# A change to a kernel

A Trainium2 kernel in raw Bass. Each change is traced through the code before it is run; then its result is given, and at the end why.

## The inputs

The reference program's inputs, by name, type and shape:

~~~text
x: float32 [8, 256, 512]
ctx_2048: float32 [8, 256, 512]
L0_attn_qkv_w: float32 [1536, 512]
L0_attn_qkv_b: float32 [1536]
L0_attn_gate_w: float32 [512, 512]
L0_attn_gate_b: float32 [512]
L0_attn_proj_w: float32 [512, 512]
L0_attn_proj_b: float32 [512]
L0_attn_norm_w: float32 [512]
L0_xattn_Wq: float32 [1024, 512]
L0_xattn_Wk: float32 [512, 128]
L0_xattn_Wv: float32 [512, 128]
L0_xattn_Wsk: float32 [512, 128]
L0_xattn_Wsv: float32 [512, 128]
L0_xattn_Wo: float32 [512, 512]
L0_ffn_base_w: float32 [512, 512]
L0_ffn_base_b: float32 [512]
L0_ffn_router_w: float32 [8, 512]
L0_ffn_router_b: float32 [8]
L0_ffn_lora_A: float32 [8, 512, 16]
L0_ffn_lora_B: float32 [8, 16, 512]
~~~

## The kernel

This version passes the check below. Parts that the changes do not touch are left out, as marked.

~~~python
from contextlib import ExitStack
import numpy as np
import concourse.bass as bass
from concourse import mybir
F32 = mybir.dt.float32
BF16 = mybir.dt.bfloat16
ALU = mybir.AluOpType
ACT = mybir.ActivationFunctionType
AX = mybir.AxisListType
P = 128
S = 32
NB, N, C = 8, 256, 512
T = N // P
KT = C // P
HA, DA = 16, 32
HT = P // DA
TOK = P // HA
GRP = P // TOK
HB, KVB, DB = 32, 8, 16
G = HB // KVB
WIN = 64
QB = N // S
# ... lines 23 to 29 stand in the diff
def constants():
    f = {}
    f["eye"] = np.eye(P)
    f["ones"] = np.ones((P, P))
    f["ramp"] = np.broadcast_to(np.arange(E, 0, -1.0), (P, E))
    f["neghalf"] = np.full((P, 2), -0.5)
    f["halfm"] = np.tile(np.kron(np.eye(2), np.ones((DB, 1))), (4, 1))
# ... lines 37 to 39 left out
    sel = np.zeros((HT, S, HT, P))
# ... lines 41 to 48 left out
    tokhot, other = np.zeros((HT, S, P)), np.zeros((HT, S, 4, P))
# ... lines 50 to 54 left out
    b["rep"] = np.tile(np.tile(np.eye(S), (1, G)), (4, 1))
# ... lines 56 to 92 left out
    def pack(d):
        at, cols = {}, 0
        for name, a in d.items():
            at[name] = (cols, a.shape[1]); cols += a.shape[1]
        return at, np.concatenate(list(d.values()), axis=1).astype(np.float32)
    return pack(f), pack(b)
def program(nc, d, out):
    (f_at, f_arr), (b_at, b_arr) = constants()
    ctx = ExitStack()
    with ctx:
        def sb(name, shape, dt=F32):
            return ctx.enter_context(nc.sbuf_tensor(name, shape, dt))
# ... lines 105 to 115 left out
        class Chain:
# ... lines 117 to 121 left out
            def link(self, ins):
                self.k += 1
                ins.then_inc(self.s.sem, 1)
                self.eng.wait_ge(self.s.sem, self.s.per * self.b + self.k)
# ... lines 126 to 128 left out
        CB = b_at["maxp0"][0]
# ... lines 130 to 132 left out
        eye, ones, ramp, neghalf, halfm = fc("eye"), fc("ones"), fc("ramp"), fc("neghalf"), fc("halfm")
        eyeb, rep = bc("eye"), bc("rep")
        key = bc("key").rearrange("p (c n) -> p c n", c=2)
        tri = bc("tri").rearrange("p (b q) -> p b q", b=2)
        slopes = bc("slopes").rearrange("p (f n) -> p f n", f=2)
        places = bc("places").rearrange("p (c n) -> p c n", c=QB)
        side = bc("side").rearrange("p (j n) -> p j n", j=KB)
        sel = bc("sel").rearrange("p (c g) -> p c g", c=HT)
        tokhot, other = bc("tokhot"), bc("other")
        mask_nat = bc("mask_nat").rearrange("p (c n) -> p c n", c=2)
# ... lines 143 to 160 left out
        xq_t = sb("xq_t", [P, KT, N], BF16)
# ... lines 162 to 165 left out
        k8 = sb("k8", [P, T, S, HA])
        v8t = [nat[:, t, t, :].rearrange("p (j d) -> p j d", j=GRP) for t in range(T)]
        kv_bd = sb("kv_bd", [P, KT, P])
        p_a = sb("p_a", [P, HA, P])
        max_a = sb("max_a", [P, 2, HT, HT])
# ... lines 171 to 176 stand in the diff
        out_a = sb("out_a", [P, T, C])
        q8 = sb("q8", [P, T, S, HA])
        stats = sb("stats", [P, T, 6])
        mv_a = sb("mv_a", [P, T, 2])
        rs_a = sb("rs_a", [P, 5, T])
        x1 = sb("x1", [P, T, C])
        x1_t = sb("x1_t", [P, KT, N])
# ... lines 184 to 191 stand in the diff
        maxt_b = sb("maxt_b", [P, 2, QB, P], BF16)
        p_b = sb("p_b", [P, 2, 4, 4 * P])
        o_nat = sb("o_nat", [P, G * QB, S])
        rinv_b = sb("rinv_b", [P, G * QB])
        on_b = sb("on_b", [P, G * QB, S])
        o_fb = sb("o_fb", [P, G, N])
# ... lines 198 to 201 left out
        x2_t = sb("x2_t", [P, KT, N])
# ... lines 203 to 209 left out
        ps = ctx.enter_context(nc.psum_tensor("ps", [P, 8, 512], F32))
        bank = lambda k: ps[:, k, :]
        bankb = lambda k: ps[:, k, :].bitcast(BF16)
# ... lines 213 to 239 left out
        kept = Signal("kept", 0)
        pkept = Signal("pkept", 0)
# ... lines 242 to 261 left out
        m_parts = Signal("m_parts", 2)
        m_turn = Signal("m_turn", 2)
        m_here = Signal("m_here", 2)
        st_full = Signal("st_full", 8)
        pa_here = Signal("pa_here", 2)
        oa_full = Signal("oa_full", 2)
# ... lines 268 to 287 left out
        ct_here = Signal("ct_here", 2)
        k_full = Signal("k_full", 1)
        k_here = Signal("k_here", 4)
        v_full = Signal("v_full", 1)
        v_here = Signal("v_here", 1)
# ... lines 293 to 297 left out
        q_here = Signal("q_here", 2)
        sb_full = Signal("sb_full", 16)
        sb_max = Signal("sb_max", 16)
        mb_parts = Signal("mb_parts", 2)
        mb_turn = Signal("mb_turn", 2)
        mb_here = Signal("mb_here", 2)
# ... lines 304 to 332 left out
        out1 = Signal("out1", 1)
# ... lines 334 to 337 left out
        ch = {n: Chain("ch_" + n, k) for n, k in dict(a1=2, a2=6, a2o=6, a3=4, a4=3, b2=6, b3=2, b4=3, c1=15, c2=3).items()}
        block = ctx.enter_context(nc.Block())
        xv = d["x"].rearrange("b (t p) c -> b p t c", p=P)
        cv = d["ctx_2048"].rearrange("b (t p) c -> b p t c", p=P)
# ... lines 342 to 347 stand in the diff
            return (0, 2, 3)[w] if b < 2 else 0
        def run(eng, stages, early=None, late=None, mix=None):
            def step(i):
                if early and i == -1:
# ... lines 352 to 356 left out
                for lag, stage in stages:
                    if 0 <= i - lag < NB:
# ... lines 359 to 362 left out
        def _(sp):
            rows = lambda w, n, k: w[n * P:(n + k) * P, :].rearrange("(a p) c -> p a c", p=P)
# ... lines 365 to 367 left out
            for n in range(2):
                sp.dma_start(raw[n], rows(d["L0_attn_qkv_w"], 4 * n, 4)).then_inc(raw_in[n].sem, 16)
            x_load(0)
            for n in range(2):
                sp.dma_start(raw_v[n], rows(d["L0_attn_qkv_w"], 8 + 2 * n, 2)).then_inc(v_in.sem, 16)
            sp.dma_start(cf[:, :], d["const_f"]).then_inc(cf_in.sem, 16)
            sp.dma_start(cb[:, P:], d["const_b"][:, P:CB]).then_inc(cb_in.sem, 16)
            sp.dma_start(qkv_bias[:, :], row(d["L0_attn_qkv_b"]).to_broadcast([P, 3 * C])).then_inc(bias_in.sem, 16)
            for n in range(2):
# ... lines 377 to 382 stand in the diff
                (maxq_b[:, :, :, :, :].rearrange("p f i r s -> p (f i r s)"), d["const_b"][:, CB + P:]),
# ... lines 384 to 395 stand in the diff
                sp.dma_start(wk_raw[:, n * KT:(n + 1) * KT, :],
                             d["L0_xattn_" + w].rearrange("(k p) n -> p k n", p=P)).then_inc(mix_in.sem, 16)
            for n, w in enumerate(("Wsv", "Wv")):
                sp.dma_start(wkv[:, 2 + n, :, :], d["L0_xattn_" + w].rearrange("(k p) n -> p k n", p=P)).then_inc(wv_in.sem, 16)
            def late():
                sp.wait_ge(signed.sem, 4)
                sp.wait_ge(summed.sem, 4)
                for n in range(2):
                    sp.dma_start(raw_base[n], rows(d["L0_ffn_base_w"], 2 * n, 2)).then_inc(base_in.sem, 16)
                sp.dma_start(router_nat, d["L0_ffn_router_w"]).then_inc(rout_in.sem, 16)
            def mix():
                loads = []
                for k in range(KVB):
                    at = (k % 4) * S + (k // 4) * DB
# ... lines 410 to 416 left out
                for dst, src in loads:
                    sp.dma_start(dst, src).then_inc(late_in.sem, 16)
# ... lines 419 to 445 left out
        def _(pool):
# ... lines 447 to 460 left out
            def a1(b):
# ... lines 462 to 464 left out
                for t in range(T):
                    ins = pool.tensor_tensor(x_res[:, t, :], x_in[:, t, :], proj_bias[:, :], ALU.add)
# ... lines 467 to 481 left out
            def b4(b):
                vb_here(pool, b)
                pool.tensor_tensor(rs_b[:, 1, :], rs_b[:, 0, :], neghalf, ALU.pow).then_inc(rb_here.sem, 1)
            def c1(b):
                x2_turn(pool, b)
                for t in range(T):
                    ins = pool.tensor_tensor(z_c[:, t, :], x2[:, t, :], base_bias[:, :], ALU.add)
# ... lines 489 to 494 left out
        def _(act):
            act.dma_start(cb[:, 0:P], d["const_b"][:, 0:P]).then_inc(eye_in.sem, 16)
# ... lines 497 to 499 left out
            def turned_keep(n):
                act.wait_ge(turned.sem, n + 1)
                act.activation(qkv_sign[:, :, n * C:(n + 1) * C].rearrange("p k (j o) -> p k j o", j=4),
                               ps[:, 2 * n:2 * n + 2, :].bitcast(BF16).rearrange("p b (k j o) -> p (b k) j o", k=2, j=4),
                               ACT.Copy).then_inc(kept.sem, 1)
# ... lines 505 to 515 left out
            def base_keep(b, part):
# ... lines 517 to 519 left out
                if part == 0:
                    act.activation(rl[:, :, 0:E], ps[:, 4, 0:KT * E].rearrange("p (k e) -> p k e", e=E), ACT.Copy).then_inc(kept.sem, 1)
                act.activation(base_t[:, 2 * part:2 * part + 2, :], ps[:, 6:8, :], ACT.Copy).then_inc(kept.sem, 1)
            def b1_mix(b):
# ... lines 524 to 534 left out
            def a1(b):
                xq_turn(act, b)
                pr_full.before(act, b)
                act.activation(xq_t[:, :, :].rearrange("p k (t n) -> p t k n", t=T),
                               bankb(0).rearrange("p (t k n) -> p t k n", t=T, k=KT), ACT.Copy).then_inc(xq_here.sem, 1)
            def a1_state(b):
                kv_full(act, b)
                for s in range(HT):
                    ins = act.activation(kv_bd[s * S:(s + 1) * S, :, s * S:(s + 1) * S],
                                          bank(0)[s * S:(s + 1) * S, :].rearrange("p (k n) -> p k n", k=KT)[:, :, s * S:(s + 1) * S], ACT.Copy)
                ins.then_inc(kv_here.sem, 1)
            def a1_q(b):
                qt_turn(act, b)
                act.activation(q_t[:, :, :], bank(1).rearrange("p (k n) -> p k n", k=KT), ACT.Copy).then_inc(qt_here.sem, 1)
            def a1_v(b):
                vt_turn(act, b)
                for t in range(T):
                    act.activation(v8t[t].rearrange("p (c a) d -> p a c d", a=HT),
# ... lines 553 to 564 stand in the diff
                               accum_out=st_a[:, 3, t:t + 1]).then_inc(sq_here.sem, 1)
            def a3_t(b):
                oq_turn(act, b)
                act.activation(xq_t[:, :, :].rearrange("p k (t n) -> p t k n", t=T),
                               bankb(0).rearrange("p (t k n) -> p t k n", t=T, k=KT), ACT.Copy).then_inc(oq_here.sem, 1)
            def norm_apply(z, rs, row, dst, t):
                return act.activation(dst[:, t, :], z[:, t, :], ACT.Identity, scale=rs[:, row + 1, t:t + 1], bias=rs[:, row + 2, t:t + 1])
            def a4(b, t):
                    sa_here(act, b)
                    x2_here.before(act, b)
                    norm_apply(out_a, rs_a, 2, x1, t).then_inc(x1_here.sem, 1)
# ... lines 576 to 583 left out
            def b1_x1(b, t):
                    x1_turn(act, b, t + 1)
                    act.activation(x1_t[:, :, t * P:(t + 1) * P], bank(6 + t).rearrange("p (k n) -> p k n", k=KT),
                                   ACT.Copy).then_inc(x1t_here.sem, 1)
            def b1_c(b, t):
                    c_turn(act, b, t + 1)
                    act.activation(c_t[:, :, t * P:(t + 1) * P], bank(6 + t).rearrange("p (k n) -> p k n", k=KT),
                                   ACT.Copy).then_inc(ct_here.sem, 1)
            def b1_kc(b):
                kc_full(act, b)
                k_here.before(act, b)
                act.activation(kc_b[:, :], bank(0)[:, 0:N], ACT.Copy).then_inc(kc_here.sem, 1)
            def b1_k(b, src):
                if src:
# ... lines 598 to 603 stand in the diff
                    act.activation(k_b[:, half, :, src, :],
                                   (kc_b[:, :], bank(6)[:, 0:N])[src].rearrange("p (c k) -> p c k", c=QB), ACT.Copy,
                                   scale=halfm[:, half:half + 1]).then_inc(k_here.sem, 1)
            def b1_v(b):
                v_full(act, b)
                act.activation(v_b[:, :, :, 0:DB], bank(7).rearrange("p (j g d) -> p j g d", j=KB, g=KVB), ACT.Copy).then_inc(v_here.sem, 1)
            def b1_qc(b, n):
                qc_full(act, b, n + 1)
                q_here.before(act, b)
                act.activation(qc_b[:, n, :], bank(0), ACT.Copy).then_inc(qc_here.sem, 1)
            def b2(b, half):
                mb_turn(act, b, half + 1)
                act.activation(maxt_b[:, half, :, :], bankb(4).rearrange("p (i n) -> p i n", i=QB), ACT.Copy).then_inc(mb_here.sem, 1)
            def b3(b, m):
# ... lines 618 to 624 left out
                act.activation(p_b[:, j % 2, :, 0:cols], ps[:, 4:8, 0:cols], ACT.Exp, scale=DB ** -0.5).then_inc(pb_here.sem, 1)
            def c1_x2(b, t):
                    x2_turn(act, b, t + 1)
                    act.activation(x2_t[:, :, t * P:(t + 1) * P], bank(1).rearrange("p (k n) -> p k n", k=KT),
                                   ACT.Copy).then_inc(x2t_here.sem, 1)
            def c1(b):
                lg_here(act, b)
                act.activation(g_c[:, 2, :, :], g_c[:, 1, :, :], ACT.Exp).then_inc(ex_here.sem, 1)
            def c2(b):
                gm_turn(act, b)
                act.activation(gm_t[:, :, :], bank(1)[:, 0:2 * P].rearrange("p (t n) -> p t n", t=T), ACT.Copy).then_inc(gmt_here.sem, 1)
            of = lambda f, n: lambda b: f(b, n)
            of = lambda f, *n: lambda b: f(b, *n)
            run(act, [(C_, of(b3, 2)), (C_, of(b3, 3)), (C_, of(b3, 4)), (C_, of(b3, 5)), (C_, of(b3, 6)), (C_, of(b3, 7)), (B, of(b1_k, 0)),
                      (B, of(b1_qc, 1)), (A, a1_q), (A, a1_state), (A, a1_v), (A, of(a2_m, 0)), (A, of(a2_x, 0)), (A, of(base_keep, 0)), (A, of(base_keep, 1)), (A, b1_mix),
                      (C_, of(b4_x2, 0)), (C_, of(b4_x2, 1)), (B, of(a4, 0)), (B, of(a4, 1)), (B, of(b1_x1, 0)), (B, of(b1_x1, 1)),
                      (A, of(a3_sq, 0)), (B, b1_v), (A, of(a2_m, 1)), (B, of(b1_k, 1)), (A, of(a2_x, 1)), (A, of(b1_c, 0)), (A, of(b1_c, 1)),
                      (A, of(a3_sq, 1)), (C_, of(c1_x2, 0)), (C_, of(c1_x2, 1)), (C_, c1), (A, of(b1_qc, 0)), (A, b1_kc), (A, a3_t),
                      (C_, c2), (B, of(b2, 0)), (NEXT, a1), (B, of(b2, 1)), (B, of(b3, 0)), (B, of(b3, 1)), (C_, c2_y)], early, late)
        @block.tensor
        def _(pe):
            pe.wait_ge(eye_in.sem, 16)
            def sign_turn(n):
                for k in range(KT):
                    for j in range(4):
                        mm = pe.transpose(bankb(2 * n + k // 2)[:, (k % 2) * C + j * P:(k % 2) * C + (j + 1) * P],
                                          sgn[n % 2][:, j, k * P:(k + 1) * P], eyeb)
# ... lines 652 to 656 left out
            pe.wait_ge(kept.sem, 1)
            def early():
# ... lines 659 to 662 left out
                pe.matmul(bank(1)[:, 0:4], ones, abs_sums[:, 0:4], start=True, stop=True).then_inc(total.sem, 1)
                pe.wait_ge(cb_in.sem, 16)
            def late():
                pe.wait_ge(signed.sem, 6)
                sign_turn(3)
# ... lines 668 to 674 stand in the diff
                if not (isinstance(b, int) and b == 0):
                    return
                if part == 0:
# ... lines 678 to 683 stand in the diff
                else:
                    pe.wait_ge(kept.sem, 5)
                for k in (2 * part, 2 * part + 1):
                    for j in range(4):
                        mm = pe.transpose(bank(6 + k % 2)[:, j * P:(j + 1) * P], raw_base[j // 2][:, j % 2, k * P:(k + 1) * P], eye)
                mm.then_inc(turned.sem, 1)
            def keep_on(b, alone, n):
                if isinstance(b, int) and b == alone:
                    for _ in range(n):
                        pe.matmul(bank(0 if alone else 5), eyeb, bc("sel"), start=True, stop=True)
# ... lines 694 to 700 left out
            def a1_qkv(b, t, which=range(3)):
                for w in which:
                    n = 3 * t + w
                    if isinstance(b, int) and b == 0:
                        pe.wait_ge(kept.sem, min(n, 2) + 1)
# ... lines 706 to 732 left out
            def a1_state(b):
# ... lines 734 to 739 left out
            def a1_v(b, t):
                if t == 0:
                    qt_here(pe, b)
                    kv_here(pe, b)
                    if not (isinstance(b, int) and b < 2):
                        ob_read(pe, b - 2)
                keep_on(b, 0, 4)
                t8_here(pe, b, 3 * t + 3)
                carried(pe, "pe")
                for j in range(GRP):
                    c, a = j // HT, j % HT
                    mm = pe.transpose(bank(a)[:, (t * 4 + c) * DA:(t * 4 + c + 1) * DA],
                                      v8[a * S:(a + 1) * S, c * TOK:(c + 1) * TOK, :].rearrange("p n h -> p (n h)"),
# ... lines 753 to 781 stand in the diff
                    for c in quarters:
# ... lines 783 to 804 stand in the diff
                        for f in range(KT):
                            mm = pe.matmul(bank(2)[:, f * P:(f + 1) * P], q_t[:, f, :], kv_bd[:, f, :], start=True, stop=True)
                        mm.then_inc(rec_full.sem, 1)
            def a3_t(b):
                keep_on(b, 0, 8)
                o_round(pe, b)
                kc_here(pe, b)
                for t in range(T):
                    for k in range(KT):
                        mm = pe.transpose(bankb(0)[:, t * C + k * P:t * C + (k + 1) * P], xq[:, t, k * P:(k + 1) * P], eyeb)
# ... lines 815 to 837 left out
            def b1_c(b, t):
                if t == 0:
                    if isinstance(b, int) and b == 0:
                        pe.wait_ge(pkept.sem, 1)
                        pe.wait_ge(kept.sem, 6)
# ... lines 843 to 848 left out
            def b1_qc(b, n, ks):
# ... lines 850 to 870 left out
            def b1_q(b, n, ks):
# ... lines 872 to 880 left out
            def b1_k(b):
# ... lines 882 to 885 left out
            def b1_v(b, js):
                if isinstance(b, int) and b == 0:
                    pe.wait_ge(wv_in.sem, 32)
                x1t_here(pe, b)
                for j in js:
                    for k in range(KT):
                        for n in range(4):
                            c, src = n // 2, n % 2
                            at = 2 * S * j + S * c
                            mm = pe.matmul(bank(7)[n * S:(n + 1) * S, j * P:(j + 1) * P], (c_t, x1_t)[src][:, k, at:at + S],
                                           wkv[:, 2 + src, k, :], start=(k == 0), stop=(k == KT - 1))
                if KB - 1 in js:
# ... lines 898 to 936 stand in the diff
                for i in range(QB):
                    mm = pe.transpose(bankb(4)[:, i * P:(i + 1) * P], maxq_b[:, half, i, :, :].rearrange("p r s -> p (r s)"), eyeb)
                mm.then_inc(mb_turn.sem, 1)
            def b3_s(b, m):
                half, j = m // KB, m % KB
                keep_on(b, NB - 1, 4)
                if m == 0:
                    mb_here(pe, b)
                    sb_max(pe, b)
# ... lines 946 to 951 left out
                for r in range(4):
                    at = slice(r * S, r * S + 10)
# ... lines 954 to 962 left out
            def b3_w(b, m):
                half, j = m // KB, m % KB
# ... lines 965 to 976 left out
            def b4(b, t, n):
# ... lines 978 to 1010 left out
            def c2(b, t, half):
# ... lines 1012 to 1019 left out
                for k in (2 * half, 2 * half + 1):
# ... lines 1021 to 1024 left out
            of = lambda f, n: lambda b: f(b, n)
            of = lambda f, *n: lambda b: f(b, *n)
            run(pe, [(C_, of(b3_s, 0)), (A, of(a1_qkv, 1, [0])), (C_, of(b3_s, 1)), (A, of(a1_qkv, 1, [1])), (C_, of(b3_w, 0)),
                     (C_, of(b3_s, 2)), (A, of(a1_qkv, 1, [2])), (C_, of(b3_w, 1)), (C_, of(b3_s, 3)), (C_, of(b3_w, 2)), (C_, of(b3_s, 4)),
                     (C_, of(b3_w, 3)), (B, of(b1_qc, 1, range(2))), (C_, of(b3_s, 5)), (C_, of(b3_w, 4)), (C_, of(b3_s, 6)),
                     (C_, of(b3_w, 5)), (C_, of(b3_s, 7)), (C_, of(b3_w, 6)), (C_, of(b3_w, 7)), (B, of(b1_qc, 1, range(2, KT))),
                     (A, a1_qt), (A, a1_state), (A, of(a1_v, 0)), (C_, of(b4, 0, 0)), (A, of(a1_v, 1)), (C_, of(b4, 0, 1)),
                     (A, of(a2_s, 0, range(HT))), (C_, of(b4, 1, 0)), (C_, of(b4, 1, 1)), (A, of(a2_m, 0)), (A, proj_total), (A, of(a2_x, 0, range(HT))), (A, of(base_turn, 0)), (A, of(base_turn, 1)),
                     (A, of(a2_v, 0)), (B, of(b1_x1, 0)), (B, of(b1_x1, 1)), (B, of(b1_v, range(2))), (A, of(a2_s, 1, range(HT))),
                     (B, of(b1_q, 1, range(2))), (B, of(b1_v, range(2, KB))), (A, of(a2_m, 1)), (B, b1_k), (A, of(a2_x, 1, range(HT))),
                     (A, of(b1_c, 0)), (B, of(b1_q, 0, range(2))), (A, of(a2_v, 1)), (A, a2_rec), (A, of(b1_c, 1)),
                     (B, of(b1_q, 0, range(2, KT))), (B, of(b1_q, 1, range(2, KT))), (C_, of(c1_x2, 0)), (B, of(b2, 0, 0)),
                     (C_, of(c1_x2, 1)), (A, of(b1_qc, 0, range(2))), (B, of(b2, 0, 1)), (C_, of(c1, 0)), (C_, of(c1, 1)),
                     (A, of(b1_qc, 0, range(2, KT))), (B, of(b2, 0, 2)), (A, b1_kc), (A, a3_t), (B, of(b2, 0, 3)), (C_, c2_gates),
                     (A, of(a3, 0)), (C_, of(c2, 0, 0)), (B, of(b2_max, 0)), (A, of(a3, 1)), (B, of(b2, 1, 0)), (NEXT, a1),
                     (B, of(b2, 1, 1)), (C_, of(c2, 0, 1)), (C_, of(c2_lora, 0)), (B, of(b2, 1, 2)), (NEXT, of(a1_qkv, 0, [0])), (C_, of(c2, 1, 0)),
                     (B, of(b2, 1, 3)), (NEXT, of(a1_qkv, 0, [1])), (C_, of(c2, 1, 1)), (C_, of(c2_lora, 1)), (B, of(b2_max, 1)), (NEXT, of(a1_qkv, 0, [2]))], early, late)
        @block.vector
        def _(dve):
            def a0_max(b):
# ... lines 1045 to 1048 left out
                c.link(dve.tensor_scalar(st_a[:, 0, :], st_a[:, 7, :], 1e-5, None, ALU.max))
# ... lines 1050 to 1072 left out
            def late():
# ... lines 1074 to 1077 left out
                dve.tensor_copy(proj_sign[:, :, :].rearrange("p k (j o) -> p k j o", j=4),
                                ps[:, 6:8, :].bitcast(BF16).rearrange("p b (k j o) -> p (b k) j o", k=2, j=4)).then_inc(pkept.sem, 1)
            def proj_scale(b):
# ... lines 1081 to 1092 left out
            def a0_round(b):
# ... lines 1094 to 1096 left out
                dve.tensor_scalar(xq[:, :, :], y_a, MAGIC, MAGIC, ALU.add, ALU.subtract).then_inc(x_round.sem, 1)
            def a3_round(b):
# ... lines 1099 to 1101 left out
                dve.tensor_scalar(xq[:, :, :], y_a, MAGIC, MAGIC, ALU.add, ALU.subtract).then_inc(o_round.sem, 1)
            def a1_nat(b, t, which=range(3)):
                for w in which:
                    qkv_full(dve, b, 3 * t + w + 1)
                    dve.scalar_tensor_tensor(nat[:, t, w, :], bank(nat_bank(b, w)), st_a[:, 2, t:t + 1], qkv_bias[:, w * C:(w + 1) * C],
                                             ALU.mult, ALU.add).then_inc(nat_here.sem, 1)
            def a1_t8(b, t, which):
                for w in which:
                    dst = (q8[:, t, :, :], k8[:, t, :, :], v8[:, :, :])[w]
# ... lines 1111 to 1113 left out
                    dve.transpose(dst.rearrange("p n h -> p h n"), nat[:, t, w, :].rearrange("p (h d) -> p h d", d=DA)).then_inc(t8_here.sem, 1)
            def a2_max(b, t):
                    c = ch["a2"]
                    if t == 0:
# ... lines 1118 to 1133 stand in the diff
                    c = ch["a2o"]; c.start(dve, b, 3 * t + 2 * part)
                    if part == 0:
                        if t == 0:
# ... lines 1137 to 1144 stand in the diff
                    ins = dve.tensor_tensor(out_a[:, t, :].rearrange("p (h d) -> p h d", d=DA),
                                            out_a[:, t, :].rearrange("p (h d) -> p h d", d=DA),
                                            rinv_a[:, :].unsqueeze(2).to_broadcast([P, HA, DA]), ALU.mult)
                    if t == 0:
                        ins.then_inc(outa_here.sem, 1)
                    else:
                        ins.then_inc(out1.sem, 1)
                        c.end()
            def a2_rec(b):
                    out1(dve, b)
                    rec_full(dve, b)
                    dve.tensor_tensor(out_a[:, 1, :], bank(2), out_a[:, 1, :], ALU.add).then_inc(outa_here.sem, 1)
            def a3_ms(b):
                sq_here(dve, b)
                dve.tensor_scalar(rs_a[:, 0, :], st_a[:, 3, :], 1.0 / C, EPS_RMS, ALU.mult, ALU.add).then_inc(ms_here.sem, 1)
            def a3(b, part):
                c = ch["a3"]; c.start(dve, b, part)
                if part == 0:
                    rms_here(dve, b)
                    for t in range(T):
                        ins = dve.scalar_tensor_tensor(out_a[:, t, :], out_a[:, t, :], rs_a[:, 1, t:t + 1], norm_w[:, :], ALU.mult, ALU.mult)
# ... lines 1166 to 1173 left out
            def a3_z(b, t):
                    x_kept(dve, b)
                    pr_full(dve, b, t + 1)
                    dve.scalar_tensor_tensor(out_a[:, t, :], bank(0), st_a[:, 6, t:t + 1], x_res[:, t, :], ALU.mult, ALU.add).then_inc(za_here.sem, 1)
# ... lines 1178 to 1187 left out
            def norm_shift(b, mv, rs, row, rstd, done):
                rstd(dve, b)
                dve.scalar_tensor_tensor(rs[:, row + 2, :], mv[:, :, 0], -1.0, rs[:, row + 1, :], ALU.mult, ALU.mult).then_inc(done.sem, 1)
# ... lines 1191 to 1199 left out
            def b1_q(b, n):
# ... lines 1201 to 1203 left out
                dve.tensor_tensor(q_b[:, :, 2 * n:2 * n + 2, :].rearrange("p i h q -> p h i q"), cols(bank(4 + n)), cols(qc_b[:, n, :]),
                                  ALU.add).then_inc(q_here.sem, 1)
            def b2(b, half, pair, n):
# ... lines 1207 to 1213 left out
                    ins.then_inc(sb_max.sem, 1)
            def b2_max(b, half):
# ... lines 1216 to 1224 left out
                dve.tensor_tensor(part[2], m1, part[1], ALU.subtract).then_inc(mb_parts.sem, 1)
                if half:
                    c.end()
            half = G * QB // 2
# ... lines 1229 to 1235 left out
            def b3_on(b, r):
# ... lines 1237 to 1241 left out
                dve.tensor_tensor(on_b[:, :, r * DB:(r + 1) * DB], o_nat[:, :, 0:DB],
                                  rinv_b[:, :].unsqueeze(2).to_broadcast([P, G * QB, DB]), ALU.mult).then_inc(on_here.sem, 1)
                if r:
                    c.end()
            def b3_of(b, n):
                        on_here(dve, b)
                        dve.transpose(o_fb[:, 2 * n:2 * n + 2, :].rearrange("p h (i q) -> p (h i) q", q=S),
                                      on_b[:, n * half:(n + 1) * half, :]).then_inc(of_here.sem, 1)
            def b4_z(b, t):
                wo_full(dve, b, t + 1)
                dve.tensor_tensor(x1[:, t, :], bank(4 + t), x1[:, t, :], ALU.add).then_inc(zb_here.sem, 1)
            def b4(b, part):
# ... lines 1254 to 1261 left out
            def c1(b):
# ... lines 1263 to 1269 left out
                dve.tensor_tensor(gr(1), gr(0), wide(0), ALU.subtract).then_inc(lg_here.sem, 1)
            def c1_top(b, part):
# ... lines 1272 to 1276 left out
                if part < 2:
                    at = (2, 5)[part]
# ... lines 1279 to 1293 left out
                dve.scalar_tensor_tensor(gr(10), gr(9), SCALING, wide(5), ALU.mult, ALU.mult).then_inc(g1.sem, 1); g1(dve, b, 3)
                gm_turn.before(dve, b)
                for t in range(T):
                    ins = dve.tensor_tensor(gm[:, t, :].rearrange("p (e r) -> p e r", e=E), pl[:, t, E:E + P].rearrange("p (e r) -> p e r", e=E),
# ... lines 1298 to 1309 left out
                if part == T:
                    c.end()
            def c2_y(b):
                norm_shift(b, mv_c, rs_c, 0, rc_here, sc_here)
            of = lambda f, *n: lambda b: f(b, *n)
            of = lambda f, *n: lambda b: f(b, *n)
            run(dve, [(A, of(a1_t8, 1, (0,))), (NEXT, a0), (A, of(a1_t8, 1, (1,))), (C_, of(b3_on, 0)), (C_, of(b3, 1)), (C_, of(b3_on, 1)),
                      (C_, of(b3_of, 0)), (C_, of(b3_of, 1)), (A, of(a1_t8, 1, (2,))), (A, of(a2_max, 0)), (A, proj_scale), (C_, of(b4_z, 0)),
                      (C_, of(b4, 0)), (C_, of(b4_z, 1)), (C_, of(b4, 1)), (C_, of(b4, 2)), (C_, b4_x2), (A, of(a2_out, 0, 0)),
                      (A, of(a2_out, 0, 1)), (A, of(a2_max, 1)), (A, of(a2_out, 1, 0)), (A, of(a2_out, 1, 1)), (A, a2_rec), (B, of(b1_q, 0)),
                      (A, a3_ms), (B, of(b1_q, 1)), (A, of(a3, 0)), (B, of(b2, 0, 0, 0)), (B, of(b2, 0, 0, 1)), (A, of(a3, 1)),
                      (B, of(b2, 0, 1, 0)), (B, of(b2, 0, 1, 1)), (C_, c1), (A, a3_round), (C_, of(c1_top, 0)), (C_, of(c1_top, 1)),
                      (B, of(b2, 0, 2, 0)), (B, of(b2, 0, 2, 1)), (C_, of(c1_top, 2)), (B, of(b2, 0, 3, 0)), (B, of(b2, 0, 3, 1)),
                      (B, of(b2_max, 0)), (A, of(a3_z, 0)), (NEXT, a0_round), (A, of(a4_stats, 0)), (A, of(a3_z, 1)), (B, of(b2, 1, 0, 0)),
                      (B, of(b2, 1, 0, 1)), (B, of(b2, 1, 1, 0)), (B, of(b2, 1, 1, 1)), (A, of(a4_stats, 1)), (C_, of(c2_z, 0)),
                      (B, of(b2, 1, 2, 0)), (B, of(b2, 1, 2, 1)), (NEXT, of(a1_nat, 0, (0,))), (B, of(b2, 1, 3, 0)), (B, of(b2, 1, 3, 1)),
                      (B, of(b2_max, 1)), (A, of(a4_stats, 2)), (NEXT, of(a1_nat, 0, (1,))), (C_, of(c2, 0)), (C_, of(c2_z, 1)),
                      (C_, of(c2, 1)), (NEXT, of(a1_t8, 0, (0,))), (NEXT, of(a1_nat, 0, (2,))), (C_, of(c2, 2)), (NEXT, of(a1_t8, 0, (1,))),
                      (C_, c2_y), (NEXT, of(a1_nat, 1, (0,))), (NEXT, of(a1_t8, 0, (2,))), (A, a4), (NEXT, of(a1_nat, 1, (1,))),
                      (NEXT, of(a1_nat, 1, (2,))), (B, of(b3, 0))], early, late)
# ... lines 1330 to 1347 left out
~~~

## The check

Each version is built for the chip and then run in the instruction-level simulator with its race detector on. The run must end, and the outputs must be finite and agree with the reference within bounds. A version can fail by a data race, a semaphore race, a deadlock, NaN or inf, wrong values, a read of memory that it has not written, or a refusal by the build. The simulator fills memory that was never written with NaN and refuses most reads of bytes that still belong to an earlier tile.

## Change 1, to the kernel above

~~~diff
--- before.py
+++ after.py
@@ -23,7 +23,7 @@
 KB = N // (2 * S)
 E, R = 8, 16
 SCALING = 2.0
-EARLY, LATE = 6, 1 + KVB + KT
+EARLY, LATE = 7, 1 + KVB + KT
 BIG = -1.0e30
 MAGIC = 12582912.0
 EPS_RMS, EPS_LN = 1e-6, 1e-5
@@ -171,6 +171,9 @@
         maxp_a = sb("maxp_a", [P, HT, S], BF16)
         piece = [maxp_a[:, :, p:3 * HT:3] for p in range(3)]
         maxt_a = sb("maxt_a", [P, P], BF16)
+        maxp_0 = sb("maxp_0", [P, HT, S], BF16)
+        piece_0 = [maxp_0[:, :, p:3 * HT:3] for p in range(3)]
+        maxt_0 = sb("maxt_0", [P, P], BF16)
         sum_a = sb("sum_a", [P, HA, DA])
         v8 = sum_a[:, :, :].rearrange("p a b -> p (a b)").rearrange("p (n h) -> p n h", h=HA)
         rinv_a = sb("rinv_a", [P, HA])
@@ -184,8 +187,10 @@
         c_t = sb("c_t", [P, KT, N])
         qc_b = sb("qc_b", [P, 2, 2 * N])
         kc_b = sb("kc_b", [P, N])
-        q_b = sb("q_b", [P, QB, G, S])
-        k_b = sb("k_b", [P, 2, QB, 2, S])
+        qk_b = sb("qk_b", [P, 2 * QB * G * S])
+        q_b = qk_b[:, 0:QB * G * S].rearrange("p (i g s) -> p i g s", i=QB, g=G)
+        k_b = qk_b[:, QB * G * S:].rearrange("p (f c s k) -> p f c s k", f=2, c=QB, s=2)
+        p_0 = qk_b[:, :].rearrange("p (a n) -> p a n", n=P)
         v_b = sb("v_b", [P, KB, KVB, S])
         max_b = sb("max_b", [P, 2, 2, QB, 4])
         maxq_b = sb("maxq_b", [P, 2, QB, 4, S], BF16)
@@ -342,6 +347,10 @@
         ov = out.rearrange("b (t p) c -> b p t c", p=P)
         one = lambda v, b: v[bass.ds(b, 1), :, :, :].rearrange("a p t c -> p (a t) c")
         NEXT, A, B, C_, D_ = -1, 0, 1, 2, 3
+        def apart(b, t):
+            return isinstance(b, int) and b == 0 and t == 1
+        def a_bank(b, t):
+            return 4 if apart(b, t) else 0
         def ff_bank(b, t):
             return 2 + t if isinstance(b, int) and b == NB - 1 else 1
         def nat_bank(b, w):
@@ -377,6 +386,7 @@
                 sp.dma_start(raw_proj[n], rows(d["L0_attn_proj_w"], 2 * n, 2)).then_inc(proj_in.sem, 16)
             early_loads = [
                 (maxp_a[:, :, :], d["const_b"][:, CB:CB + P].rearrange("p (a s) -> p a s", a=HT)),
+                (maxp_0[:, :, :], d["const_b"][:, CB:CB + P].rearrange("p (a s) -> p a s", a=HT)),
                 (proj_bias[:, :], row(d["L0_attn_proj_b"]).to_broadcast([P, C])),
                 (norm_w[:, :], row(d["L0_attn_norm_w"]).to_broadcast([P, C])),
                 (router_bias[:, :], row(d["L0_ffn_router_b"]).to_broadcast([P, E])),
@@ -384,12 +394,12 @@
                 (base_bias[:, :], row(d["L0_ffn_base_b"]).to_broadcast([P, C])),
             ]
             assert len(early_loads) == EARLY
-            for dst, src in early_loads[:2]:
+            for dst, src in early_loads[:3]:
                 sp.dma_start(dst, src).then_inc(w_in.sem, 16)
             sp.wait_ge(signed.sem, 2)
             sp.wait_ge(summed.sem, 2)
             sp.dma_start(wq_raw, d["L0_xattn_Wq"].rearrange("(k p) n -> p k n", p=P)).then_inc(mix_in.sem, 16)
-            for dst, src in early_loads[2:]:
+            for dst, src in early_loads[3:]:
                 sp.dma_start(dst, src).then_inc(w_in.sem, 16)
             sp.wait_ge(turned.sem, 3)
             for n, w in enumerate(("Wsk", "Wk")):
@@ -553,12 +563,13 @@
                                    ps[:, 0:4, t * P:(t + 1) * P].rearrange("p a (c d) -> p a c d", c=4), ACT.Copy).then_inc(vt_here.sem, 1)
             def a2_m(b, t):
                 m_turn(act, b, t + 1)
-                act.activation(maxt_a[:, :], bankb(3)[:, 0:P], ACT.Copy).then_inc(m_here.sem, 1)
+                act.activation((maxt_0 if apart(b, t) else maxt_a)[:, :], bankb(a_bank(b, t) + 3)[:, 0:P], ACT.Copy).then_inc(m_here.sem, 1)
             def a2_x(b, t):
-                if t == 1:
+                if t == 1 and not apart(b, t):
                     oa_full(act, b, 1)
                 st_full(act, b, 4 * t + 4)
-                act.activation(p_a[:, :, :].rearrange("p (a h) n -> p a (h n)", a=HT), ps[:, 0:HT, :], ACT.Exp, scale=DA ** -0.5).then_inc(pa_here.sem, 1)
+                dst = p_0 if apart(b, t) else p_a
+                act.activation(dst[:, :, :].rearrange("p (a h) n -> p a (h n)", a=HT), ps[:, a_bank(b, t):a_bank(b, t) + HT, :], ACT.Exp, scale=DA ** -0.5).then_inc(pa_here.sem, 1)
             def a3_sq(b, t):
                 outa_here(act, b, t + 1)
                 act.activation(nat[:, t, 0, :], out_a[:, t, :], ACT.Square,
@@ -598,6 +609,8 @@
                     k_full(act, b)
                 else:
                     kc_here(act, b)
+                    if isinstance(b, int) and b == 0:
+                        oa_full(act, 0)
                     if not (isinstance(b, int) and b == 0):
                         pb_here(act, b - 1)
                 for half in range(2):
@@ -668,7 +681,7 @@
             def proj_total(b):
                 if not (isinstance(b, int) and b == 0):
                     return
-                pe.wait_ge(kept.sem, 3)
+                out1(pe, 0)
                 pe.wait_ge(summed.sem, 6)
                 pe.matmul(bank(4)[:, 0:2], ones, abs_sums[:, 4:6], start=True, stop=True).then_inc(total.sem, 1)
             def base_turn(b, part):
@@ -678,6 +691,7 @@
                     pe.wait_ge(pkept.sem, 1)
                     pe.wait_ge(scaled.sem, 4)
                     pe.wait_ge(rout_in.sem, 16)
+                    out1(pe, 0)
                     for k in range(KT):
                         pe.transpose(bank(4)[:, k * E:(k + 1) * E], router_nat[0:E, k * P:(k + 1) * P], eye[0:E, 0:E])
                     pe.wait_ge(base_in.sem, 32)
@@ -753,29 +767,31 @@
                                       eye[a * S:(a + 1) * S, a * S:(a + 1) * S])
                 mm.then_inc(vt_turn.sem, 1)
             def a2_s(b, t, quarters):
-                    keep_on(b, 0, 8 if t else 4)
+                    keep_on(b, 0, 0 if t else 4)
                     t8_here(pe, b)
                     if 0 in quarters:
                         if t == 0:
                             vt_here(pe, b)
+                        elif apart(b, t):
+                            pe.wait_ge(kept.sem, 3)
+                            pe.wait_ge(pkept.sem, 1)
                         else:
                             outa_here(pe, b, 1)
                         for a in range(HT):
                             rows = slice(a * S, (a + 1) * S)
-                            pe.matmul(bank(a), tokhot[rows, :], other[rows, :], start=True, stop=False)
+                            pe.matmul(bank(a_bank(b, t) + a), tokhot[rows, :], other[rows, :], start=True, stop=False)
                     for c in quarters:
                         toks = slice(c * TOK, (c + 1) * TOK)
                         for a in range(HT):
                             rows = slice(a * S, (a + 1) * S)
-                            mm = pe.matmul(bank(a)[:, c * P:(c + 1) * P], q8[rows, t, toks, :].rearrange("p n h -> p (n h)"),
+                            mm = pe.matmul(bank(a_bank(b, t) + a)[:, c * P:(c + 1) * P], q8[rows, t, toks, :].rearrange("p n h -> p (n h)"),
                                            k8[rows, t, toks, :].rearrange("p n h -> p (n h)"), start=False, stop=(c == HT - 1))
                             if c == HT - 1 and a % 2:
                                 mm.then_inc(s_full.sem, 1)
             def a2_m(b, t):
-                    keep_on(b, 0, 11)
                     m_parts(pe, b, t + 1)
                     carried(pe, "pe")
-                    pe.transpose(bankb(3)[:, 0:P], maxp_a[:, :, :].rearrange("p a s -> p (a s)"), eyeb).then_inc(m_turn.sem, 1)
+                    pe.transpose(bankb(a_bank(b, t) + 3)[:, 0:P], (maxp_0 if apart(b, t) else maxp_a)[:, :, :].rearrange("p a s -> p (a s)"), eyeb).then_inc(m_turn.sem, 1)
             def a2_x(b, t, quarters):
                     if 0 in quarters:
                         m_here(pe, b, t + 1)
@@ -783,22 +799,22 @@
                         toks = slice(c * TOK, (c + 1) * TOK)
                         for a in range(HT):
                             rows = slice(a * S, (a + 1) * S)
-                            pe.matmul(bank(a)[:, c * P:(c + 1) * P], sel[rows, c, :], maxt_a[rows, :], start=(c == 0), stop=False)
+                            pe.matmul(bank(a_bank(b, t) + a)[:, c * P:(c + 1) * P], sel[rows, c, :], (maxt_0 if apart(b, t) else maxt_a)[rows, :], start=(c == 0), stop=False)
                         for a in range(HT):
                             rows = slice(a * S, (a + 1) * S)
-                            mm = pe.matmul(bank(a)[:, c * P:(c + 1) * P], k8[rows, t, toks, :].rearrange("p n h -> p (n h)"),
+                            mm = pe.matmul(bank(a_bank(b, t) + a)[:, c * P:(c + 1) * P], k8[rows, t, toks, :].rearrange("p n h -> p (n h)"),
                                            q8[rows, t, toks, :].rearrange("p n h -> p (n h)"), start=False, stop=(c == HT - 1))
                             if c == HT - 1:
                                 mm.then_inc(st_full.sem, 1)
             def a2_v(b, t):
-                    keep_on(b, 0, 6)
                     pa_here(pe, b, t + 1)
+                    src = p_0 if apart(b, t) else p_a
                     for c in range(4):
                         for a in range(HT):
-                            pe.matmul(bank(0)[a * S:(a + 1) * S, c * P:(c + 1) * P], v8t[t][:, c * HT + a, :],
-                                      p_a[:, a * HT + c, :], start=True, stop=True)
+                            pe.matmul(bank(a_bank(b, t))[a * S:(a + 1) * S, c * P:(c + 1) * P], v8t[t][:, c * HT + a, :],
+                                      src[:, a * HT + c, :], start=True, stop=True)
                         for a in range(HT):
-                            mm = pe.matmul(bank(1)[a * S:(a + 1) * S, c * P:(c + 1) * P], ones[:, 0:S], p_a[:, a * HT + c, :],
+                            mm = pe.matmul(bank(a_bank(b, t) + 1)[a * S:(a + 1) * S, c * P:(c + 1) * P], ones[:, 0:S], src[:, a * HT + c, :],
                                            start=True, stop=True)
                     mm.then_inc(oa_full.sem, 1)
             def a2_rec(b):
@@ -898,39 +914,43 @@
                     mm.then_inc(v_full.sem, 1)
             strip = [slice(r * S, (r + 1) * S) for r in range(4)]
             def b2(b, half, pair):
-                keep_on(b, NB - 1, (0, 0, 6, 6, 4, 4, 2, 2)[4 * half + pair])
-                if pair:
+                alone = isinstance(b, int) and b == NB - 1
+                if pair == 0:
+                    if half:
+                        mb_here(pe, b, 1)
+                    else:
+                        q_here(pe, b)
+                        k_here(pe, b)
+                        v_here(pe, b)
+                        if not alone:
+                            ct_here(pe, b + 1)
+                elif not alone:
                     sb_max(pe, b, 8 * half + 2 * pair)
-                elif half:
-                    mb_here(pe, b, 1)
-                else:
-                    q_here(pe, b)
-                    k_here(pe, b)
-                    v_here(pe, b)
-                    if not (isinstance(b, int) and b + 1 >= NB):
-                        ct_here(pe, b + 1)
                 seen = [(i, slice(max(i - 2, 0), i + 1)) for i in (2 * pair, 2 * pair + 1)]
                 o = lambda r, i, n: bank(4 + r)[:, (i % 2) * N:(i % 2) * N + 2 * n * S].rearrange("p (c k) -> p c k", c=n)
-                for i, keys in seen:
-                    n = min(i, 2) + 1
-                    for r in range(4):
-                        pe.matmul(bank(4 + r)[:, (i % 2) * N:(i % 2) * N + 2 * n * S], q_b[strip[r], i, :, :].rearrange("p h q -> p (h q)"),
-                                  k_b[strip[r], half, keys, :, :].rearrange("p c s k -> p (c s k)"),
-                                  start=(i % 2 == 0), stop=False, skip_group_check=True)
-                for i, keys in seen:
-                    n = min(i, 2) + 1
-                    for r in range(4):
-                        at = slice(r * S, r * S + 3)
-                        pe.matmul(bank(4 + r)[:, (i % 2) * N:(i % 2) * N + 2 * n * S], slopes[at, half, :], places[at, keys, :], start=False, stop=False, skip_group_check=True)
-                for i, keys in seen:
-                    n = min(i, 2) + 1
-                    for r in range(4):
-                        if i < 2:
-                            mm = pe.matmul(o(r, i, n)[:, i, :], rep[strip[r], :], mask_nat[strip[r], 1, :], start=False, stop=True, skip_group_check=True)
-                        else:
-                            mm = pe.matmul(o(r, i, n)[:, 0:3:2, :], rep[strip[r], :], mask_nat[strip[r], :, :], start=False, stop=True, skip_group_check=True)
-                        if i % 2 and r % 2:
-                            mm.then_inc(sb_full.sem, 1)
+                for strips in ((range(2), range(2, 4)) if alone else (range(4),)):
+                    if alone and pair:
+                        sb_max(pe, b, 8 * half + 2 * pair - 1 + strips[0] // 2)
+                    for i, keys in seen:
+                        n = min(i, 2) + 1
+                        for r in strips:
+                            pe.matmul(bank(4 + r)[:, (i % 2) * N:(i % 2) * N + 2 * n * S], q_b[strip[r], i, :, :].rearrange("p h q -> p (h q)"),
+                                      k_b[strip[r], half, keys, :, :].rearrange("p c s k -> p (c s k)"),
+                                      start=(i % 2 == 0), stop=False, skip_group_check=True)
+                    for i, keys in seen:
+                        n = min(i, 2) + 1
+                        for r in strips:
+                            at = slice(r * S, r * S + 3)
+                            pe.matmul(bank(4 + r)[:, (i % 2) * N:(i % 2) * N + 2 * n * S], slopes[at, half, :], places[at, keys, :], start=False, stop=False, skip_group_check=True)
+                    for i, keys in seen:
+                        n = min(i, 2) + 1
+                        for r in strips:
+                            if i < 2:
+                                mm = pe.matmul(o(r, i, n)[:, i, :], rep[strip[r], :], mask_nat[strip[r], 1, :], start=False, stop=True, skip_group_check=True)
+                            else:
+                                mm = pe.matmul(o(r, i, n)[:, 0:3:2, :], rep[strip[r], :], mask_nat[strip[r], :, :], start=False, stop=True, skip_group_check=True)
+                            if i % 2 and r % 2:
+                                mm.then_inc(sb_full.sem, 1)
             def b2_max(b, half):
                 keep_on(b, NB - 1, 3)
                 mb_parts(pe, b, half + 1)
@@ -1118,16 +1138,18 @@
                         c.start(dve, b)
                         if isinstance(b, int) and b == 0:
                             dve.wait_ge(w_in.sem, W_IN)
+                    at = a_bank(b, t)
+                    part = piece_0 if apart(b, t) else piece
                     for n in range(2):
                         s_full(dve, b, 2 * t + n + 1)
                         dve.tensor_reduce(max_a[:, 0, 2 * n:2 * n + 2, :],
-                                          ps[:, 2 * n:2 * n + 2, :].rearrange("p a (c n) -> p a c n", c=HT),
+                                          ps[:, at + 2 * n:at + 2 * n + 2, :].rearrange("p a (c n) -> p a c n", c=HT),
                                           AX.X, ALU.max).then_inc(s_max.sem, 1)
                     s_max(dve, b, 2 * t + 2)
-                    c.link(dve.tensor_scalar(piece[0], max_a[:, 0, :, :], -1.0, None, ALU.mult))
-                    c.link(dve.scalar_tensor_tensor(max_a[:, 1, :, :], max_a[:, 0, :, :], -1.0, piece[0], ALU.mult, ALU.subtract))
-                    c.link(dve.tensor_copy(piece[1], max_a[:, 1, :, :]))
-                    dve.tensor_tensor(piece[2], max_a[:, 1, :, :], piece[1], ALU.subtract).then_inc(m_parts.sem, 1)
+                    c.link(dve.tensor_scalar(part[0], max_a[:, 0, :, :], -1.0, None, ALU.mult))
+                    c.link(dve.scalar_tensor_tensor(max_a[:, 1, :, :], max_a[:, 0, :, :], -1.0, part[0], ALU.mult, ALU.subtract))
+                    c.link(dve.tensor_copy(part[1], max_a[:, 1, :, :]))
+                    dve.tensor_tensor(part[2], max_a[:, 1, :, :], part[1], ALU.subtract).then_inc(m_parts.sem, 1)
                     if t:
                         c.end()
             def a2_out(b, t, part):
@@ -1137,8 +1159,8 @@
                             x1_here.before(dve, b)
                         oa_full(dve, b, t + 1)
                         back = lambda k: bank(k).rearrange("p (n h) -> p h n", h=HA)
-                        c.link(dve.transpose(sum_a[:, :, :], back(1)))
-                        dve.transpose(out_a[:, t, :].rearrange("p (h d) -> p h d", d=DA), back(0)).then_inc(c.s.sem, 1)
+                        c.link(dve.transpose(sum_a[:, :, :], back(a_bank(b, t) + 1)))
+                        dve.transpose(out_a[:, t, :].rearrange("p (h d) -> p h d", d=DA), back(a_bank(b, t))).then_inc(c.s.sem, 1)
                         return
                     c.s(dve, b, 3 * t + 2)
                     c.link(dve.reciprocal(rinv_a[:, :], sum_a[:, :, 0]))
~~~

### Trace

1. Hunks in order.
- `EARLY` goes from 6 to 7, counting loads on `w_in`.
- New `maxp_0` and `maxt_0` are bf16 [128,128] in effect, 256 bytes per partition each; `piece_0` views `maxp_0`.
- `q_b` and `k_b` become views of one `qk_b`, and `p_0` views all of it.
- `apart(b, t)` is true only for integer b = 0, t = 1; `a_bank` then gives 4.
- SP loads `maxp_0`; the split moves from `[:2]` to `[:3]`.
- ACT `a2_m` and `a2_x` use `maxt_0`, `p_0` and banks 4 to 7 when apart, and the `oa_full` wait drops there.
- ACT `b1_k` with src 0 gains `oa_full(act, 0)` for b = 0.
- PE `proj_total` replaces `kept` >= 3 by `out1(pe, 0)`; `base_turn` part 0 gains `out1(pe, 0)`.
- PE `a2_s`, `a2_m`, `a2_x` and `a2_v` take `a_bank`; several `keep_on` calls go.
- PE `b2` splits into strip halves for the last batch.
- DVE `a2_max` and `a2_out` take `a_bank` and `piece_0`.
- No hunk touches any `run(...)` list.

2. Load count. `early_loads` held `maxp_a`, `proj_bias`, `norm_w`, `router_bias`, `maxq_b` and `base_bias`, which is 6. With `maxp_0` it is 7, so `assert len(early_loads) == EARLY` holds. DVE waits `w_in.sem` for `W_IN` before the first `a2_max`; the definition of `W_IN` is left out, so whether it follows `EARLY` cannot be seen.

3. Shapes. `q_b` takes 8*4*32 = 1024 columns and `k_b` takes 2*8*2*32 = 1024, totalling 2048. `p_0` with n = 128 gives a = 16 = `HA`, and `"p (a h) n -> p a (h n)"` gives [128, 4, 512], matching four banks. `piece_0[p]` picks columns p:12:3, four of them, giving [128, 4, 4] as `max_a[:, 0]` has. The new SBUF is 512 bytes per partition. For `p_0` and `maxt_0` the operands are a plain ACT write to SBUF and PE reads of SBUF, both legal.

4. Do `p_0` and `q_b`/`k_b` collide for batch 0? PE `a2_v(0,1)` reads `p_0` and increments `oa_full` to 2. DVE passes `oa_full(dve, b, t + 1)` = 2 in `a2_out(0,1,0)` before its later `b1_q(0, n)` writes. ACT writes `k_b` with src 0 only after `oa_full(act, 0)`, the full count of 2. The src 1 write comes later on the same ACT queue. The overlap is ordered by those waits.

5. Are banks 4 to 7 free at `a2_s(0,1)`? `sign_turn(2)` writes banks 4 and 5, drained by `turned_keep(2)`, which brings `kept` to 3. `sign_turn(3)` writes banks 6 and 7, drained by the DVE copy into `proj_sign`, which increments `pkept`. The new lines `pe.wait_ge(kept.sem, 3)` and `pe.wait_ge(pkept.sem, 1)` cover both. `keep_on(b, 0, n)` writes bank 5; its copies in `a2_m` and `a2_v` are gone and `a2_s` at t = 1 passes 0, so none printed falls between `a2_s(0,1)` and `a2_v(0,1)`.

6. `proj_total` and `base_turn` also use banks 4, 6 and 7, hence their new waits. Where do they stand relative to the work they wait for? The PE list, in A-stage order at i = 0, reads: `a1_v(0)`, `a1_v(1)`, `a2_s(0)`, `(A, of(a2_m, 0)), (A, proj_total), (A, of(a2_x, 0, range(HT))), (A, of(base_turn, 0)), (A, of(base_turn, 1))`, `(A, of(a2_v, 0))`, then `a2_s(1)`, `a2_m(1)`, `a2_x(1)`, `a2_v(1)`, `a2_rec`.
The runner walks the list in order (`for lag, stage in stages`), so PE meets `proj_total` before `a2_s(1)` and the t = 1 stages after it.

7. What does `out1(pe, 0)` need? `out1 = Signal("out1", 1)` has one increment per batch. By the use `out1(dve, b)` in `a2_rec`, batch 0 means value 1. The only printed increment is in DVE `a2_out`, in the branch `else: ins.then_inc(out1.sem, 1)`, taken when t = 1, part 1. For batch 0 this is the first increment.
Could some other producer lift it? Nothing else in the printed lines increments `out1`, and the name pairs only with that branch.

8. Following the chain back with values. `out1` = 1 needs DVE `a2_out(0,1,1)`. That comes after `a2_out(0,1,0)`, which waits `oa_full` >= 2. `oa_full` is incremented once per PE `a2_v`, so 2 needs `a2_v(0,1)` on PE. It stands after `proj_total` on the same PE stream, which cannot move past its semaphore wait.
DVE stops even earlier: `a2_out(0,0,0)` needs `oa_full` >= 1 from `a2_v(0,0)`, also behind `proj_total`. ACT `a2_x(0,0)` needs `st_full` >= 4 from PE `a2_x(0,0)`, again behind it. So `oa_full` stays 0, `out1` stays 0 and PE waits for ever.

9. Does PE skip this wait? `proj_total` returns early only when b is not integer 0. Batch 0 at i = 0 must be an integer here, since the `kept` and `summed` waits and the `total` increment of the passing code hang on it. The wait is therefore emitted. The second wait in `base_turn(0, 0)` has the same cycle: it too stands before `a2_v(0)`.

10. `a2_s(0,1)` no longer waits `outa_here`, and `m_parts`, `st_full` and `pa_here` counts are unchanged at two, eight and two per batch. Do buffers clash between t = 0 and t = 1? `max_a` is rewritten by DVE in program order with its old chain. `maxp_0`, `maxt_0` and `p_0` are separate from the t = 0 ones. Nothing fails here before the PE stop.

11. `b2` for the last batch. For pair 1, half 0, the waits are `sb_max` 2 - 1 + 0 = 1, then 2 - 1 + 1 = 2; for pair 3, half 1, they are 8 + 6 - 1 = 13 and 14. Each strip half waits for the read of its own two banks if DVE reads two banks per increment, whose lines are left out. `sb_full` still receives two increments per pair (r = 1 and r = 3). This code is never reached.

12. Weighing. The first thing met is the PE wait in `proj_total` for batch 0, certain on every schedule, since the awaited increment depends on later instructions of the same stream. The unseen `W_IN` is only a possible fault, and its race would need a stale count. The forecast is a deadlock at `out1(pe, 0)`.

Verdict before the run: it deadlocks (chance of passing: 3 in 100).

### Result

The version deadlocked.

~~~text
DeadlockException: Deadlock detected!
simulate(): machine quiescent with 21 timeline(s) still parked — deadlock:
  core 0 I-1452: parked on SemWait { wait: SyncWait { sync_type: semaphore, id: 212, ant_name: Some("out1"), wait_mode: sem_ge_imm, wait_value: Some(1), wait_reg: None }, receive_overhead_ns: 12 }
  core 0 I-175: parked on SemWait { wait: SyncWait { sync_type: semaphore, id: 150, ant_name: Some("ms_here"), wait_mode: sem_ge_imm, wait_value: Some(1), wait_reg: None }, receive_overhead_ns: 35 }
  core 0 I-406: parked on SemWait { wait: SyncWait { sync_type: semaphore, id: 144, ant_name: Some("st_full"), wait_mode: sem_ge_imm, wait_value: Some(4), wait_reg: None }, receive_overhead_ns: 8 }
[cut]
~~~

## Trying a fix

Steps 7 to 9 found it: I-1452, parked on `out1` at 1, is the PE wait in `proj_total`; the ACT's `st_full` 4 hangs behind it. `base_turn` repeats the slip. The later t = 1 stages must wait for the setup, and `b1_c` for their bank 6 read.

~~~diff
--- before.py
+++ after.py
@@ -682,5 +682,5 @@
                 if not (isinstance(b, int) and b == 0):
                     return
-                out1(pe, 0)
+                pe.wait_ge(kept.sem, 3)
                 pe.wait_ge(summed.sem, 6)
                 pe.matmul(bank(4)[:, 0:2], ones, abs_sums[:, 4:6], start=True, stop=True).then_inc(total.sem, 1)
@@ -692,5 +692,4 @@
                     pe.wait_ge(scaled.sem, 4)
                     pe.wait_ge(rout_in.sem, 16)
-                    out1(pe, 0)
                     for k in range(KT):
                         pe.transpose(bank(4)[:, k * E:(k + 1) * E], router_nat[0:E, k * P:(k + 1) * P], eye[0:E, 0:E])
@@ -774,5 +773,5 @@
                             vt_here(pe, b)
                         elif apart(b, t):
-                            pe.wait_ge(kept.sem, 3)
+                            pe.wait_ge(kept.sem, 6)
                             pe.wait_ge(pkept.sem, 1)
                         else:
@@ -857,4 +856,5 @@
                         pe.wait_ge(pkept.sem, 1)
                         pe.wait_ge(kept.sem, 6)
+                        pa_here(pe, b, 2)
                     c_here(pe, b)
                     k_here.before(pe, b)
~~~

Both backward waits go. `kept` at 6 says that `base_keep` has drained banks 4, 6 and 7 before `a2_s(0,1)`, and `pa_here` at 2 protects bank 6 from `b1_c(0,0)`; its producers stand earlier in the PE and ACT lists. The risks left are the unseen `W_IN`, and `keep_on` in `a3_t`, which writes bank 5 and rests on a left-out wait likely to cover the read in `a2_out`. Chance of passing: 80 in 100.

The patched version passed the check.

The pass confirms that the deadlock is gone; the patched version was not run on a chip. It cures the fault. It gives up overlap: scores at t = 1 wait for the last `base_keep`, and PE takes `pa_here` at 2 one stage sooner, in `b1_c`. No run tested that `b1_c` line alone. `W_IN`, and what orders `keep_on` in `a3_t` after the read of bank 5, remain guesses at left-out lines.

## Why change 1 failed

The rule comes from the code: an engine's queue meets its waits in order, so a stage may not wait for a result that needs a later stage of the same queue.

Before the change `proj_total` stood at the same place, but its wait on `kept` at 3 looked backward: PE had already waited for that count in `a1_qkv`. The increments behind `summed` at 6 are left out, and that kernel passed.

The Trainium skill's page on debugging hangs lists unsatisfiable semaphore waits as a cause, so a chip would hang too (not run).

Banks 4, 6 and 7 are shared in batch 0 by the setup and the second attention tile. Either may go first, but the later one has to wait for the earlier one's readers.

The trace in hindsight. The forecast was right. Steps 6 to 8 decided it: list position, the single increment, then the chain back to `a2_v`. The list in step 6 leaves out `(A, of(b1_c, 0))`, which stands between `a2_x(1)` and `a2_v(1)`. ACT `b1_c` copies from `bank(6 + t)`, so for batch 0 the PE stage may overwrite bank 6 while the second exponential still reads it. Steps 5 and 10 did not weigh this; the lines of PE `b1_c` that would decide it are left out, and the patched version waits there for `pa_here` at 2.

Step 5 finds banks 4 to 7 free from the drains of `sign_turn` alone. With the setup left ahead of `a2_s(0,1)`, the count has to be `kept` at 6, which covers `base_keep` as well.

Recounted: 7 loads, 2048 columns, 16 heads, `st_full` 4 per t, `sb_max` 1, 2, 13 and 14. The result settles step 9's point that the wait is emitted for batch 0. Step 8's place for the DVE stop passes over `proj_scale`, earlier in the DVE list with its waits left out, so DVE may park there. The `W_IN` doubt of step 2 and the two-bank reads of step 11 rest on left-out lines; that the patched version passed suggests both are sound. Step 4 leans on the unseen default count of `oa_full(act, 0)`.

To carry over. When a stage gains a wait on a later result, find the increments that bring its semaphore to the awaited count and check that nothing they depend on stands behind the stage in the same engine's queue. Where two users share banks, let the one that stands later in the list wait for the last reader of the earlier one, and check each stage listed between the later user's write and its read.
